# A change to a kernel

A Trainium2 kernel in raw Bass for eight cores. Each change is traced through the code before it is run; then its result is given, and at the end why.

## The inputs

From the reference program:

~~~python
kernel_name = 'mk_macaron_d1_jaxref_4096_70c49c'
~~~

The reference program's inputs, by name, type and shape, before any split over the cores:

~~~text
L0_attn_x: float32 [2, 4096, 4096]
L0_attn_Wq: float32 [4096, 4096]
L0_attn_Wk: float32 [128, 4096]
L0_attn_Wv: float32 [128, 4096]
L0_attn_Wo: float32 [4096, 4096]
L0_ffn_W_base: float32 [4096, 4096]
L0_ffn_b_base: float32 [4096]
L0_ffn_W_router: float32 [8, 4096]
L0_ffn_A: float32 [8, 16, 4096]
L0_ffn_B: float32 [8, 4096, 16]
~~~

## The kernel

This version passes the check below. Parts that the changes do not touch are left out, as marked.

~~~python
import numpy as np
import concourse.bass as bass
import concourse.mybir as mybir
from concourse.bass_utils import run_bass_kernel_spmd
from contextlib import ExitStack
F32 = mybir.dt.float32
BF16 = mybir.dt.bfloat16
AX = mybir.AxisListType
ALU = mybir.AluOpType
ACT = mybir.ActivationFunctionType
D = 4096
NC = 32
H = 32
# ... lines 14 to 20 left out
def resh(ap, shape):
    names = [chr(97 + i) for i in range(len(shape))]
    return ap.rearrange("p (" + " ".join(names) + ") -> p " + " ".join(names),
                        **{n: s for n, s in zip(names, shape)})
class Region:
    def __init__(self, t, off, words):
        self.t, self.off, self.end = t, off, off + words
    def f32(self, words, shape=None):
        o = self.off
        self.off += words
        assert self.off <= self.end, (self.off, self.end)
        ap = self.t[:, o:o + words]
        return resh(ap, shape) if shape else ap
# ... lines 34 to 41 left out
    def again(self):
        return Region(self.t, self.off, self.end - self.off)
def program(T):
# ... lines 45 to 57 left out
    cos_h = dt("cosx", [3, 128, 512])
    sin_h = dt("sinx", [3, 128, 512])
# ... lines 60 to 69 left out
    arena = E(nc.sbuf_tensor("arena", [128, AW], F32))
    PS = E(nc.psum_tensor("PS", [128, 4096], F32))
    bank = lambda b: PS[:, b * 512:(b + 1) * 512]
# ... lines 73 to 76 left out
    XCR = [root.sub(8192) for _ in range(3)]
    OR = root.sub(16384)
# ... lines 79 to 81 left out
    xc = [r.again().bf16(NC * 512, (NC, 512)) for r in XCR]
# ... lines 83 to 108 left out
    stats = [cst.f32(48, (8, 6)) for _ in range(2)]
    meanvar = [cst.f32(2) for _ in range(2)]
    std = [cst.f32(1) for _ in range(2)]
    rstd = [cst.f32(1) for _ in range(2)]
    o1 = OR.again()
    ring_r = o1.sub(4736)
    ring4 = [ring_r.again().f32(4096)[:, k * 1024:(k + 1) * 1024] for k in range(4)]
    ring4 += [KVR.again().f32(4096)[:, k * 1024:(k + 1) * 1024] for k in (2, 3)]
    w31 = KVR.again().bf16(NC * 128, (NC, 128))
# ... lines 118 to 120 left out
    last_x = [stg[1], accr.again().f32(2048)]
    f1 = dict(ar=f_ar, acc1=accr.f32(1536), acc2=accr.f32(1536))
    bbr = o1.sub(2048)
    f1["bb"] = bbr.again().bf16(D)
    csr = [bbr.f32(512) for _ in range(4)]
    hwr = o1.sub(768)
    f1["hw"] = hwr.bf16(EXT)
    tpr = o1.sub(2048)
    xnt.append(tpr.again().bf16(D))
# ... lines 130 to 135 stand in the diff
    vTb = [sqr.bf16(512) for _ in range(2)]
    cs_of = {2: tabh, 0: (csr[0], csr[1]), 1: (csr[2], csr[3])}
    OT = OR.again().bf16(2 * H * 512, (2, H, 512))
    x1r = XCR[1].again()
    x1r_ar = XCR[1].again()
    f2 = dict(ar=x1r.bf16(NC * 136, (NC, 136)), bb=x1r.bf16(D), hw=x1r.bf16(OWN), hwd=x1r.bf16(512))
    x1r.f32(128)
    f2["xs"] = [x1r.f32(512) for _ in range(6)]
    f2["tmp"] = f2["xs"][4:6]
    kv2 = KVR.again()
    sq2 = KVR.again().f32(3072)[:, 2048:3072]
    f2["sq2"] = sq2
    f2.update(acc1=kv2.f32(1024), acc2=kv2.f32(1024), sqs=[kv2.f32(512) for _ in range(2)],
              rh=kv2.f32(1024))
    FF = {"f1": f1, "wo": f2, "f2": f2}
    kvr = KVR.again()
    krb = kvr.bf16(EXT)
    vext = kvr.bf16(NKC * 130, (NKC, 130))
    tab = [[kvr.f32(512) for _ in range(2)] for _ in range(2)]
    tab = {0: tab[0], 1: tab[1], 2: tabh}
    att = XCR[2].again()
    sgb = [att.bf16(3072) for _ in range(2)]
    rt1 = [att.f32(512) for _ in range(2)]
    rt2 = [att.f32(512) for _ in range(2)]
    qrb = [att.bf16(512) for _ in range(2)]
    utm = [att.f32(128) for _ in range(4)]
    obf = [att.bf16(128) for _ in range(8)]
    usm = [att.f32(16) for _ in range(2)]
    x2v = XCR[2].again().f32(8192)
    x1v = XCR[1].again().f32(8192)
    xbuf = [KVR.again().f32(4096), x2v[:, 0:4096], x2v[:, 4096:8192], None,
            x1v[:, 0:4096], x1v[:, 4096:8192]]
    up0 = XCR[0].again().f32(8192)
    x2s = [up0[:, 4096 + k * 1024:4096 + (k + 1) * 1024] for k in range(4)]
    x2s += [x2v[:, k * 1024:(k + 1) * 1024] for k in range(8)]
    upo = OR.again().f32(8192)
    x2s += [upo[:, k * 1024:(k + 1) * 1024] for k in range(8)]
    xc3 = [xc[0], xc[2]]
    upr = OR.again()
    tkn = {"T4": upr.bf16(16 * 512, (16, 512))}
    wst = [stg[0], stg[1], upr.f32(2048), upr.f32(2048)]
    tkn["T3"] = upr.bf16(16 * 512, (16, 512))
    tkn["T2"] = upr.bf16(16 * 512, (16, 512))
# ... lines 179 to 209 left out
    S = {n: E(nc.semaphore("s_" + n)) for n in NAMES}
    C = {n: 0 for n in NAMES}
    def up(name, key, by=1):
        C[name] += by
        T[name, key] = C[name]
        return S[name], by
    def at(name, key):
        return S[name], T.get((name, key), 1)
    TK, TV, TQ, TO, TF = 32, 33, 34, 66, 98
# ... lines 219 to 255 left out
    NO = 11
# ... lines 257 to 261 left out
    ordero += [(2 + 2 * p + row, t) for p in range(NO) for row, t in OUTS]
# ... lines 263 to 266 left out
    EV = [("f1",) + p for p in order1] + [("wo",) + p for p in ordero] + [("f2",) + p for p in order2]
    EN = {key: n for n, key in enumerate(EV)}
    MM = [("f1",) + p for p in order1] + [("wo",) + p for p in ordero] + [("f2",) + p for p in prods2]
    MN = {key: n for n, key in enumerate(MM)}
# ... lines 271 to 278 left out
    def xbuf_of(n):
        return (n - 100) % 6 if 100 <= n < 160 else n % 4
    def xbuf_before(n):
        earlier = [m for m in range(n) if xbuf_of(m) == xbuf_of(n)]
        return earlier[-1] if earlier else None
    tile_last = {}
    for of in range(32):
        tile_last[of] = ("mk", ("f1", of, 2 if of < 28 else 1))
        if of < 2 or of >= 24:
            tile_last[TO + of] = ("mout", ("wo", of, 1))
        if of < 4:
            tile_last[TF + of] = ("mk", ("f2", of, 1))
    for of, j in ((21, 1), (22, 3), (23, 6)):
        tile_last[TO + of] = ("mp", ("o", NO - 1, j))
    tile_last[TK] = ("mkv", (1, 0))
    tile_last[TV] = ("mkv", (1, 1))
    for h in range(H):
        tile_last[TQ + h] = ("mq", 2 * h + 1)
    xslot = [4, 5, 1, 2, 0, 1, 2, 0, 1, 2, 0, 3]
# ... lines 298 to 317 stand in the diff
    x2_after, nx = [], 20
    for n in range(32):
        x2_after.append([])
        while nx < 32 and nx - 8 <= n:
            x2_after[n].append(nx)
            nx += 1
    x2_of = {}
    for n, (t, c) in enumerate(x2_seq):
# ... lines 326 to 328 left out
    NU = 2 * H
# ... lines 330 to 335 left out
    TOKS = ["B11", "B21", "T2", "T1", "T3", "B22", "T4"]
# ... lines 337 to 341 left out
    def slot_free(eng, p, name):
# ... lines 343 to 345 left out
        elif n == 0:
            eng.wait_ge(*at("c2p", 31))
        elif n == 1:
            eng.wait_ge(*at("ln", ("wo", 1)))
        elif n == 2:
            eng.wait_ge(*at("mstat", ("wo", 1, 2)))
        else:
            eng.wait_ge(*at("mk", ("f2", (n - 1) // 2, 1)))
    def oblock(p, name):
        return blocko[(7 * p + PRODS.index(name)) % 8]
    def oslot_free(eng, p, name):
# ... lines 357 to 360 left out
        elif n == 2:
            eng.wait_ge(*at("mav", (NU - 1, 3)))
            eng.wait_ge(*at("qadd", NU - 1))
        elif n < 4:
            eng.wait_ge(*at("mq", NU - 1))
        else:
            eng.wait_ge(*at("mout", ("wo", (n - 4) // 2, 1)))
    def on(p, i):
        return 100 + 4 * p + i
# ... lines 370 to 379 left out
    def sync(sy):
        def half(*key):
# ... lines 382 to 384 left out
            elif m >= 2:
                sy.wait_ge(*at("cast", m - 2))
            if key == (TO + 24, 0):
                sy.wait_ge(*at("s2v", ("o", NO - 1)))
                sy.wait_ge(*at("s3c", ("o", NO - 1)))
            if key == (TO + 24, 1):
                sy.wait_ge(*at("s4v", ("o", NO - 1)))
                sy.wait_ge(*at("a12", ("o", NO - 1)))
# ... lines 393 to 399 left out
        def piece(i):
            k = xslot[i]
            earlier = [j for j in range(i) if xslot[j] == k]
            if earlier:
                sy.wait_ge(*at("normed", earlier[-1]))
# ... lines 405 to 410 left out
        def residual(n):
            if n >= len(EV):
                return
            stage, of, t = EV[n]
            k, last = xbuf_of(n), xbuf_before(n)
# ... lines 416 to 423 stand in the diff
                        sy.wait_ge(*at("acc", ("a1", last)))
            if stage == "f2":
                m = EN["wo", of, t]
                sy.wait_ge(*at("st%d" % xbuf_of(m), m))
            src = {"f1": xr_h, "wo": x1h, "f2": x2h}[stage]
            sy.dma_start(out=FF[stage]["xs"][k], in_=src[t, of]).then_inc(*up("xs%d" % k, n, 16))
# ... lines 430 to 436 stand in the diff
                sy.wait_ge(*at("st%d" % (m % 4), m))
            if n < 8:
                sy.wait_ge(*at("keep", 1))
                sy.wait_ge(*at("hwcopy", ("f1", 2)))
                sy.wait_ge(*at("mturn", (10, 3)))
# ... lines 442 to 451 stand in the diff
        piece(2)
        come(1)
        half("wa", 0)
# ... lines 455 to 475 left out
        for n in range(4):
            residual(n)
# ... lines 478 to 483 left out
        for n in range(4, 7):
            residual(n)
        tile(3)
        for n in range(7, 13):
            residual(n)
        tile(4)
# ... lines 490 to 495 stand in the diff
                sy.dma_start(out=bbh, in_=f1["bb"]).then_inc(*up("keep", 1, 16))
            if of + 3 < 32:
                tile(of + 3)
            for t in range(3):
                residual(n)
                n += 1
                if of == 25:
                    for m in ((0, 1), (2, 3), (4, 5))[t]:
                        x1_load(m)
# ... lines 505 to 530 stand in the diff
        def oload(p, i):
            if p == 0 and i < 2:
                sy.wait_ge(*at("cast", HALF[(TO + 1, i)]))
            if p == 0 and i >= 2:
                sy.wait_ge(*at("mq", NU - 1))
            if p > 0 and i == 0:
                sy.wait_ge(*at("s2v", ("o", p - 1)))
                sy.wait_ge(*at("s3c", ("o", p - 1)))
            if p > 0 and i == 1:
                sy.wait_ge(*at("s4v", ("o", p - 1)))
                sy.wait_ge(*at("a12", ("o", p - 1)))
            if p > 0 and i == 2:
                sy.wait_ge(*at("s4v", ("o", p - 1)))
                sy.wait_ge(*at("s2c", ("o", p - 1)))
            if p > 0 and i == 3:
                sy.wait_ge(*at("s2v", ("o", p - 1)))
                sy.wait_ge(*at("a22", ("o", p - 1)))
            sy.dma_start(out=wsto[i], in_=wo_h[2 + 2 * p + i // 2][:, (i % 2) * 2048:(i % 2 + 1) * 2048]
                         ).then_inc(*up("wl%d" % i, ("o", p), 16))
        oload(0, 0)
        oload(0, 1)
        residual(96)
# ... lines 553 to 565 stand in the diff
            k = x2_slot[n]
            if n >= 20:
                sy.wait_ge(*at(c2(n - 8), n - 8))
            for of in (c, c + 1):
                m = EN["wo", of, t]
                sy.wait_ge(*at("st%d" % xbuf_of(m), m))
            if n < 12:
                sy.wait_ge(*at("mp", ("o", NO - 1, (4, 3, 6)[n // 4])))
            else:
                sy.wait_ge(*at("mout", ("wo", 31, 0)))
            sy.dma_start(out=resh(x2s[k], (2, 512)), in_=x2h[t, c:c + 2].rearrange("c p n -> p c n")
                         ).then_inc(*up("ry%d" % k, n, 16))
        def x2_loads_behind(first, count):
            for n in range(first, first + count):
                for m in x2_after[n]:
                    x2_load(m)
        for p in range(NO - 1):
# ... lines 583 to 589 stand in the diff
            residual(on(p + 1, 3))
        sy.wait_ge(*at("s4v", ("o", NO - 1)))
        sy.wait_ge(*at("s2c", ("o", NO - 1)))
        sy.wait_ge(*at("a22", ("o", NO - 1)))
        sy.wait_ge(*at("keep", 0))
        sy.dma_start(out=f2["ar"], in_=resh(arh, (NC, 136))).then_inc(*up("back", 0, 16))
        residual(144)
        residual(145)
        tile(TO + 25)
        residual(146)
        tile(TO + 26)
        residual(147)
        for of in range(24, 29):
            tile(TO + of + 3)
            if of == 24:
                sy.wait_ge(*at("mp", ("o", NO - 1, 5)))
                sy.dma_start(out=f2["bb"], in_=bbh).then_inc(*up("back", 1, 16))
            for t in range(2):
                residual(148 + 2 * (of - 24) + t)
            x2_load(2 * (of - 24))
            x2_load(2 * (of - 24) + 1)
        residual(158)
        residual(159)
# ... lines 613 to 615 left out
        for n in range(160, 164):
            residual(n)
# ... lines 618 to 640 left out
        def presidual(m):
# ... lines 642 to 644 left out
            elif m < 7:
                sy.wait_ge(*at("st%d" % (m - 3), 161 + m))
# ... lines 647 to 651 left out
        for n in range(164, 167):
            residual(n)
# ... lines 654 to 659 left out
        residual(167)
# ... lines 661 to 667 left out
    def gpsimd(q):
# ... lines 669 to 673 left out
        def store(stage, of, t, sums=True):
            n = EN[stage, of, t]
            f = FF[stage]
# ... lines 677 to 683 stand in the diff
                if (stage, t) in last_sum:
                    q.wait_ge(*at("acc", ("a2", last_sum[stage, t])))
                q.tensor_tensor(a1, a1, xs, ALU.add).then_inc(*up("acc", ("a1", n)))
                q.wait_ge(*at("sq", n))
                q.tensor_tensor(a2, a2, f["sqs"][n % 2], ALU.add).then_inc(*up("acc", ("a2", n)))
                last_sum[stage, t] = n
        for of, t in order1[:85]:
# ... lines 691 to 697 stand in the diff
                    q.wait_ge(*at("mk", ("f1", 31, t)))
# ... lines 699 to 724 stand in the diff
                q.wait_ge(*at("tables", (1, 1)))
            q.tensor_tensor(rt2[u % 2], rt2[u % 2], tab[u % 2][1], ALU.mult).then_inc(*up("qmul", u))
            q.wait_ge(*at("qmul", u))
# ... lines 728 to 733 left out
        for of, t in ordero[:58]:
            store("wo", of, t)
        def center2(first, count):
            for n in range(first, first + count):
                if n % 4 == 3:
                    t, c = x2_seq[n]
                    q.wait_ge(*at("ry%d" % x2_slot[n], n))
                    q.wait_ge(*at("meanback", ("wo", t)))
# ... lines 742 to 747 left out
                    q.tensor_tensor(xc3[t][:, c:c + 2, :], resh(x2s[x2_slot[n]], (2, 512)),
                                    f2["acc1"][:, tk(t)].unsqueeze(1).broadcast_to([128, 2, 512]),
                                    ALU.subtract).then_inc(*up("c2p", n))
        store("wo", 29, 0, False)
        store("wo", 30, 0, False)
        store("wo", 31, 0, False)
        center2(0, 3)
        store("wo", 29, 1, False)
        center2(3, 5)
        store("wo", 30, 1, False)
        center2(8, 5)
        store("wo", 31, 1, False)
        center2(13, 19)
        for of, t in order2:
            store("f2", of, t, False)
# ... lines 763 to 766 left out
        for n in range(164, 168):
            q.wait_ge(*at("st%d" % (n % 4), n))
        for m in range(4 * NP - 7, 4 * NP):
            q.wait_ge(*at("sp%d" % (m % 7), m))
    def scalar(a):
        def cast(*key, parts=1, behind=None):
# ... lines 773 to 781 left out
            src, dst = resh(stg[m % 2], (16, 128)), half_dst(key)
# ... lines 783 to 785 left out
            a.activation(dst[:, 16 - n:16, :], src[:, 16 - n:16, :], ACT.Copy).then_inc(*up("cast", m))
# ... lines 787 to 792 left out
        def turned(i):
            t, p = i // 4, i % 4
            for g in range(4):
                a.wait_ge(*at("mturn", (i, g)))
                a.activation(xc[t][:, 8 * g:8 * g + 8, p * 128:(p + 1) * 128],
                             resh(bankh(6 + g % 2)[:, 0:1024], (8, 128)), ACT.Copy).then_inc(*up("turned", (i, g)))
# ... lines 799 to 810 left out
        def sq(stage, of, t):
# ... lines 812 to 821 left out
            a.activation(f["sqs"][n % 2], f["xs"][xbuf_of(n)], ACT.Square).then_inc(*up("sq", n))
        def late(stage, of, t):
# ... lines 824 to 833 left out
            a.activation(s[:, 512:1024], f["xs"][xbuf_of(n)], ACT.Square).then_inc(*up("sq", n))
        def stat(stage, t, mb):
# ... lines 836 to 838 left out
            a.activation(f["acc2"][:, tk(t)], bank(mb), ACT.Square).then_inc(*up("meanback", (stage, t)))
# ... lines 840 to 889 left out
        for of, t in order1[2:6]:
# ... lines 891 to 894 left out
        for of, t in order1[6:9]:
            sq("f1", of, t)
        tile(4)
        for of in range(3, 28):
# ... lines 899 to 937 left out
        stat("f1", 1, 6)
        rs1(2)
        rs1(0)
# ... lines 941 to 946 stand in the diff
        def ocopy(u):
            a.wait_ge(*at("mtr", u))
            if u == 0:
                a.wait_ge(*at("vdone", 1))
# ... lines 951 to 957 stand in the diff
            if u >= 2:
                a.wait_ge(*at("mav", (u - 2, 3)))
            a.activation(sgb[u % 2][:, k * 512:(k + 1) * 512], bank(sc_bank(u, k)), ACT.Sigmoid,
# ... lines 961 to 967 left out
        for u in range(NU):
            qshift(u)
            if u < NU - 1:
                cast(TQ + 2 + u // 2, u % 2, parts=2)
            else:
                cast(TO + 1, 1, parts=2)
# ... lines 974 to 977 left out
        def ocast(p, name, i, summed=None):
            oslot_free(a, p, name)
            a.wait_ge(*(at("wl%d" % i, ("o", p)) if summed is None else at(summed, ("o", p))))
            a.activation(oblock(p, name), resh(wsto[i], (16, 128)), ACT.Copy).then_inc(*up(name, ("o", p)))
        ocast(0, "a11", 0)
        ocast(0, "a12", 1)
        ocopy(NU - 2)
        ocopy(NU - 1)
# ... lines 986 to 992 left out
        for p in range(NO):
            more = p + 1 < NO
# ... lines 995 to 997 left out
            else:
                tile(TO + 24)
            sq(*EV[on(p, 0)])
# ... lines 1001 to 1012 left out
        for of in range(24, 29):
# ... lines 1014 to 1051 left out
        def first_cast(p, name, i):
            slot_free(a, p, name)
            a.wait_ge(*at("wl%d" % i, p))
            a.activation(wblock(p, name), resh(wst[i], (16, 128)), ACT.Copy).then_inc(*up(name, p))
        def sum_cast(p, name, i, summed):
            slot_free(a, p, name)
            a.wait_ge(*at(summed, p))
            a.activation(wblock(p, name), resh(wst[i], (16, 128)), ACT.Copy).then_inc(*up(name, p))
# ... lines 1060 to 1087 left out
    def vector(v):
# ... lines 1089 to 1103 left out
        def normalise(i):
# ... lines 1105 to 1108 left out
            if i >= 2:
                v.wait_ge(*at("mturn", (i - 2, 3)))
# ... lines 1111 to 1119 left out
        def gating(stage, t):
# ... lines 1121 to 1132 left out
            if stage == "f1":
                v.tensor_tensor(dm, m1, m2, ALU.subtract).then_inc(*up("dmul", (stage, t)))
# ... lines 1135 to 1155 left out
        def evac(stage, of, t):
            key = (stage, of, t)
            n = EN[key]
            f = FF[stage]
            xs = f["xs"][xbuf_of(n)]
            b = bank(bank_of(key))
            v.wait_ge(*at("mout", key))
            v.wait_ge(*at("xs%d" % xbuf_of(n), n))
            if stage == "wo":
                v.tensor_tensor(xs, b, xs, ALU.add).then_inc(*up("evac", n))
            elif stage == "f1":
                v.scalar_tensor_tensor(xs, b, bh[:, of:of + 1], xs, ALU.add, ALU.add).then_inc(*up("evac", n))
            else:
                if of == 0:
                    v.wait_ge(*at("rs1", ("wo", t)))
                v.tensor_tensor(b, b, f["rh"][:, tk(t)], ALU.mult)
                v.drain()
                v.scalar_tensor_tensor(xs, b, bh[:, of:of + 1], xs, ALU.add, ALU.add).then_inc(*up("evac", n))
        def varback(stage, t, sb):
            a2 = FF[stage]["acc2"][:, tk(t)]
            v.wait_ge(*at("meanback", (stage, t)))
            v.tensor_tensor(a2, bank(sb), a2, ALU.subtract).then_inc(*up("varback", (stage, t)))
# ... lines 1178 to 1199 left out
        for of, t in order1[2:6]:
# ... lines 1201 to 1203 left out
        for of, t in order1[6:9]:
            evac("f1", of, t)
        for of in range(3, 28):
            for t in range(3):
# ... lines 1208 to 1214 stand in the diff
                        v.wait_ge(*at("meanback", ("f1", t)))
                        v.wait_ge(*at("mk", ("f1", 31, t)))
# ... lines 1217 to 1241 stand in the diff
            v.wait_ge(*at("cs%d" % t, 1))
            v.wait_ge(*at("rs1", t))
            v.tensor_tensor(tab[t][0], cs_of[t][0], a2, ALU.mult)
            v.tensor_tensor(tab[t][1], cs_of[t][1], a2, ALU.mult).then_inc(*up("tables", (t, 1)))
            v.drain()
        def rotate(src, tb, r1, r2):
            v.tensor_tensor(r1, src, tb[0], ALU.mult)
            v.tensor_tensor(r2[0:64], src[64:128], tb[1][0:64], ALU.mult)
            return v.tensor_tensor(r2[64:128], src[0:64], tb[1][64:128], ALU.mult)
# ... lines 1251 to 1258 stand in the diff
        def values(t):
            j = t % 2
            v.wait_ge(*at("mkv", (t, 1)))
# ... lines 1262 to 1267 left out
        def values_back(t):
            sl = slice(t * 4, t * 4 + 4)
            v.wait_ge(*at("mvt", t))
# ... lines 1271 to 1279 stand in the diff
        center1(32, 4)
        tables(0)
        keys(0)
        tables(1)
        center1(36, 4)
# ... lines 1285 to 1291 stand in the diff
        values_back(1)
        def rope(u):
            j = u % 2
# ... lines 1295 to 1298 left out
        def combine(u, p):
# ... lines 1300 to 1304 left out
            v.reduce_sum(resh(sm[:, 0:4], (2, 2)), win, axis=AX.X)
# ... lines 1306 to 1310 left out
            v.tensor_tensor(sm[:, 12:14], resh(sm[:, 8:12], (2, 2))[:, :, 0], resh(sm[:, 8:12], (2, 2))[:, :, 1],
# ... lines 1312 to 1325 left out
        def osum(name, x, y, op, lo, hi):
            for c in range(lo, hi - 4, 4):
                v.tensor_tensor(tko[name][:, c:c + 4, :], tko[x][:, c:c + 4, :], tko[y][:, c:c + 4, :], op)
            v.tensor_tensor(tko[name][:, hi - 4:hi, :], tko[x][:, hi - 4:hi, :], tko[y][:, hi - 4:hi, :],
                            op).then_inc(*up("tsum", ("o", name, hi)))
        for u in range(NU + 2):
            if u < NU:
# ... lines 1333 to 1335 left out
            if 1 <= u <= NU:
                combine(u - 1, 0)
            if u == NU - 2:
                v.wait_ge(*at("ocopy", 55))
                osum("T3", "B22", "B12", ALU.subtract, 0, 12)
            if u == NU - 1:
                osum("T2", "T3", "B11", ALU.add, 0, 12)
        v.wait_ge(*at("mav", (NU - 1, 3)))
        v.memset(f2["acc1"], 0.0)
        v.memset(f2["acc2"], 0.0).then_inc(*up("acczero", "wo"))
        def os3(p):
            v.wait_ge(*at("a11", ("o", p)))
            v.wait_ge(*at("wl2", ("o", p)))
            v.tensor_tensor(wsto[0], wsto[0], wsto[2], ALU.subtract).then_inc(*up("s3v", ("o", p)))
        def os1(p):
            oslot_free(v, p, "s1v")
            v.wait_ge(*at("wl2", ("o", p)))
            v.wait_ge(*at("wl3", ("o", p)))
            v.tensor_tensor(oblock(p, "s1v"), resh(wsto[2], (16, 128)), resh(wsto[3], (16, 128)),
                            ALU.add).then_inc(*up("s1v", ("o", p)))
        def os2(p):
            v.wait_ge(*at("s3v", ("o", p)))
            v.wait_ge(*at("s1v", ("o", p)))
            v.tensor_tensor(wsto[2], wsto[3], wsto[0], ALU.subtract).then_inc(*up("s2v", ("o", p)))
        def os4(p):
            oslot_free(v, p, "s4v")
            v.wait_ge(*at("wl1", ("o", p)))
            v.wait_ge(*at("s2v", ("o", p)))
            v.tensor_tensor(oblock(p, "s4v"), resh(wsto[1], (16, 128)), resh(wsto[2], (16, 128)),
                            ALU.subtract).then_inc(*up("s4v", ("o", p)))
        def oadd(p, j, b, i):
            k = xbuf_of(on(p, i))
            v.wait_ge(*at("mp", ("o", p, j)))
            v.wait_ge(*at("xs%d" % k, on(p, i)))
            return v.tensor_tensor(f2["xs"][k], b, f2["xs"][k], ALU.add)
        def opair(p):
# ... lines 1372 to 1379 stand in the diff
                os3(p + 1)
            oadd(p, 2, pb, 2).then_inc(*up("oe3", p))
            if more:
                os1(p + 1)
            oadd(p, 3, qb, 1).then_inc(*up("oe4", p))
            if more:
                os2(p + 1)
            v.wait_ge(*at("oe4", p))
            oadd(p, 4, pb, 1).then_inc(*up("evac", on(p, 1)))
            if more:
                os4(p + 1)
# ... lines 1391 to 1400 stand in the diff
        osum("T2", "T3", "B11", ALU.add, 12, 16)
        os2(0)
# ... lines 1403 to 1412 stand in the diff
        def center2(first, count):
            for n in range(first, first + count):
                if n % 4 != 3:
                    t, c = x2_seq[n]
                    v.wait_ge(*at("ry%d" % x2_slot[n], n))
                    if n % 16 == 0:
                        v.wait_ge(*at("meanback", ("wo", t)))
# ... lines 1420 to 1423 left out
                    v.tensor_tensor(xc3[t][:, c:c + 2, :], resh(x2s[x2_slot[n]], (2, 512)),
                                    bank(MB2[t][0]).unsqueeze(1).broadcast_to([128, 2, 512]),
                                    ALU.subtract).then_inc(*up("c2v", n))
# ... lines 1427 to 1444 left out
        for of in range(3):
# ... lines 1446 to 1453 left out
        def s3(p):
            v.wait_ge(*at("a11", p))
            v.wait_ge(*at("wl2", p))
            v.tensor_tensor(wst[0], wst[0], wst[2], ALU.subtract).then_inc(*up("s3v", p))
# ... lines 1458 to 1463 left out
        def s2(p):
            v.wait_ge(*at("s3v", p))
            v.wait_ge(*at("s1v", p))
            v.tensor_tensor(wst[2], wst[3], wst[0], ALU.subtract).then_inc(*up("s2v", p))
        def s4(p):
# ... lines 1469 to 1471 left out
            v.tensor_tensor(wblock(p, "s4v"), resh(wst[1], (16, 128)), resh(wst[2], (16, 128)),
                            ALU.subtract).then_inc(*up("s4v", p))
        def pair_out(p, o, src, add, dst, done):
# ... lines 1475 to 1485 left out
            v.scalar_tensor_tensor(x, dst, bh[:, of:of + 1], x, ALU.add, ALU.add).then_inc(*up(done, p))
# ... lines 1487 to 1508 left out
        for of, t in order2[3:7]:
            evac("f2", of, t)
        v.wait_ge(*at("hwcopy", ("f2", 1)))
        v.tensor_tensor(f2["hwd"], f2["hw"][:, 0:512], f2["hw"][:, 512:1024],
                        ALU.subtract).then_inc(*up("hwd", 0))
        tsum("T4", "B21", "T2", ALU.subtract)
        evac("f2", 3, 1)
        v.wait_ge(*at("mk", ("f2", 3, 1)))
# ... lines 1517 to 1531 left out
    def tensor(t_):
# ... lines 1533 to 1538 left out
        def turn(i, g):
# ... lines 1540 to 1551 left out
            pe.transpose(b[:, 896:1024], x[:, (8 * g + 7) * 128:(8 * g + 8) * 128],
                         idb).then_inc(*up("mturn", (i, g)))
        def lowrank(stage, xct, t, p):
            b, o = 4 + p // 2, (p % 2) * 256
            dst = bank(b)[:, o:o + 136]
# ... lines 1557 to 1576 left out
            pe.matmul(dst, xct[:, 31, cols], ar[:, 31, :], start=False, stop=True).then_inc(*up("mlow", (stage, t, p)))
# ... lines 1578 to 1591 left out
        def products(key, xct, k, between=None, stop=False, last=True):
            w = wtile(k)
            b = bank(bank_of(key))
            prior = before_in_bank(key)
            if prior is not None:
                pe.wait_ge(*at("evac", EN[prior]))
            for c in range(NC):
                weights(k, c)
                mm = pe.matmul(b, w[:, c, :], xct[:, c, :], start=(c == 0), stop=(stop and c == NC - 1))
                if c == NC - 1:
                    mm.then_inc(*up("mout" if stop else "mk", key))
                if between is not None:
                    between(c)
        def bias(key):
# ... lines 1606 to 1611 left out
            pe.matmul(bank(bank_of(key)), f["bb"][:, of * 128:(of + 1) * 128], f["hw"][:, tk(t)], start=False,
                      stop=True).then_inc(*up("mout", key))
        def stat(stage, t, n, mb, sb):
            f = FF[stage]
            if n == 0:
                last = EN[stage, 28, t]
                pe.wait_ge(*at("acc", ("a2", last)))
# ... lines 1619 to 1637 left out
        def group0(of, t, between=None):
# ... lines 1639 to 1646 left out
        lowrank("f1", xc[0], 0, 3)
# ... lines 1648 to 1666 left out
        for of in range(3):
# ... lines 1668 to 1672 left out
        for of in (1, 2):
            group0(of, 2)
            bias(("f1", of, 2))
        for of in range(3, 28):
            for t in range(3):
                products(("f1", of, t), xc[t], of)
                bias(("f1", of, t))
        def stat1(t, n):
            def between(c):
                if c == 18:
                    if n == 0 and t == 2:
                        pe.wait_ge(*at("turned", (11, 3)))
                        pe.wait_ge(*at("hwcopy", ("f1", 2)))
                        pe.wait_ge(*at("hwt", ("f1", 2)))
                    stat("f1", t, n, *MB[t])
# ... lines 1688 to 1694 stand in the diff
            products(("f1", of, t), xc[t], of, between)
            bias(("f1", of, t))
        group1(28, 2)
# ... lines 1698 to 1708 left out
        def keyval(t, which, between=None):
# ... lines 1710 to 1712 left out
            if (t, which) == (2, 0):
                pe.wait_ge(*at("evac", EN["f1", 28, 1]))
            if (t, which) == (2, 1):
                pe.wait_ge(*at("evac", EN["f1", 29, 1]))
            if (t, which) == (0, 0):
                pe.wait_ge(*at("evac", EN["f1", 30, 1]))
            if (t, which) == (0, 1):
                pe.wait_ge(*at("evac", EN["f1", 31, 1]))
            if (t, which) == (1, 0):
                pe.wait_ge(*at("varback", ("f1", 1)))
            for c in range(NC):
                if c % 2 == 0:
                    n = x1_of[(t, c)]
                    pe.wait_ge(*at(c1(n), n))
                weights(k, c)
                mm = pe.matmul(bank(b), w[:, c, :], xc[t][:, c, :], start=(c == 0), stop=(c == NC - 1))
                if c == NC - 1:
                    mm.then_inc(*up("mkv", (t, which)))
                if between is not None:
                    between(c)
# ... lines 1733 to 1740 stand in the diff
                pe.wait_ge(*at("vdone", 0))
            for p in range(3):
                pe.transpose(bankh(7)[:, p * 128:(p + 1) * 128], vTb[t % 2][:, p * 128:(p + 1) * 128], idb)
            pe.transpose(bankh(7)[:, 384:512], vTb[t % 2][:, 384:512], idb).then_inc(*up("mvt", t))
        def stat12(c):
            if c == 10:
                stat("f1", 1, 1, *MB[1])
            if c == 18:
                stat("f1", 1, 2, *MB[1])
# ... lines 1750 to 1754 left out
        def queries(u, between=None):
# ... lines 1756 to 1762 left out
            for c in range(NC):
                if h == 0 and c % 2 == 0:
                    n = x1_of[(hf, c)]
                    pe.wait_ge(*at(c1(n), n))
                weights(TQ + h, c)
                mm = pe.matmul(bank(u % 2), w[:, c, :], xc[hf][:, c, :], start=(c == 0), stop=(c == NC - 1))
# ... lines 1769 to 1772 left out
        def score(u, k):
# ... lines 1774 to 1782 left out
            for i, j in enumerate(js):
# ... lines 1784 to 1803 left out
        def otrans(u):
            pe.wait_ge(*at("comb", (u, 3)))
            if u > 0:
                pe.wait_ge(*at("ocopy", u - 1))
            for p in range(3):
                pe.transpose(bankh(7)[:, p * 128:(p + 1) * 128], obf[(u % 2) * 4 + p], idb)
            pe.transpose(bankh(7)[:, 384:512], obf[(u % 2) * 4 + 3], idb).then_inc(*up("mtr", u))
        def attend(u):
            def between(c):
                if u >= 1 and c in AV_AT:
                    weigh(u - 1, AV_AT[c])
                if u >= 2 and c == 17:
                    otrans(u - 2)
                if u < NU and c in SC_AT:
# ... lines 1818 to 1831 left out
        for u in range(1, NU - 1):
            queries(u + 1, attend(u))
        def first(t, u, between):
# ... lines 1835 to 1837 left out
            w = wtile(TO)
            for c in range(NC):
                if c < 31:
                    weights(TO, c)
                    pe.matmul(bank(t), w[:, c, :], OT[:, t, c, :], start=(c == 0), stop=False)
                between(c)
        def last_head(t):
            pe.wait_ge(*at("ocopy", NU - 2 + t))
            pe.matmul(bank(t), wtile(TO)[:, 31, :], OT[:, t, 31, :], start=False,
                      stop=True).then_inc(*up("mout", ("wo", 0, t)))
# ... lines 1848 to 1854 stand in the diff
                    if n == 0 and t == 0:
                        pe.wait_ge(*at("sig", (NU - 1, 5)))
                        pe.wait_ge(*at("comb", (NU - 1, 3)))
                    stat("wo", t, n, *MB2[t])
# ... lines 1859 to 1865 stand in the diff
            w, x = oblock(p, PRODS[j]), tko[TOKS[j]]
            pe.wait_ge(*at(PRODS[j], ("o", p)))
            again = not start
            for c in range(15):
                pe.matmul(b, w[:, c, :], x[:, c, :], start=(start and c == 0), stop=False, skip_group_check=again)
            pe.matmul(b, w[:, 15, :], x[:, 15, :], start=False, stop=True,
                      skip_group_check=again).then_inc(*up("mp", ("o", p, j)))
        for p in range(NO):
            pb, rb, qb = bank((p + 1) % 2), bank(2), bank(3)
            pe.wait_ge(*at("evac", on(p - 2, 3) if p >= 2 else EN["wo", 0, 1 - p]))
            oproduct(p, 0, pb, True)
            pe.wait_ge(*at("evac", on(p - 1, 0) if p > 0 else EN["wo", 1, 0]))
            oproduct(p, 1, rb, True)
            pe.wait_ge(*at("oe1", p))
            if p == 0:
                pe.wait_ge(*at("tsum", ("o", "T2", 16)))
            oproduct(p, 2, pb, False)
            pe.wait_ge(*at("evac", on(p - 1, 2) if p > 0 else EN["wo", 1, 1]))
            if p == 0:
                pe.wait_ge(*at("tsum", ("o", "T1", 16)))
            oproduct(p, 3, qb, True)
            pe.wait_ge(*at("oe3", p))
            oproduct(p, 4, pb, False)
            pe.wait_ge(*at("oe4", p))
            oproduct(p, 5, qb, False)
            pe.wait_ge(*at("evac", on(p, 1)))
            if p == 0:
                pe.wait_ge(*at("tsum", ("o", "T4", 16)))
            oproduct(p, 6, pb, False)
        for of in range(24, 29):
            for t in range(2):
                products(("wo", of, t), OT[:, t], TO + of, stop=True)
        products(("wo", 29, 0), OT[:, 0], TO + 29, stop=True)
        products(("wo", 30, 0), OT[:, 0], TO + 30, stat2(0, 0), stop=True)
        products(("wo", 31, 0), OT[:, 0], TO + 31, stat2(0, 1), stop=True)
        products(("wo", 29, 1), OT[:, 1], TO + 29, stat2(0, 2), stop=True)
        products(("wo", 30, 1), OT[:, 1], TO + 30, stat2(1, 0), stop=True)
        products(("wo", 31, 1), OT[:, 1], TO + 31, stat2(1, 1), stop=True)
# ... lines 1904 to 1912 left out
        def group2(of, t, between=None):
# ... lines 1914 to 1922 left out
        for of in range(3):
# ... lines 1924 to 1932 left out
        for of in range(3):
# ... lines 1934 to 1936 left out
        def product(p, j, b, start, low=None):
            w, x = wblock(p, PRODS[j]), tkn[TOKS[j]]
            pe.wait_ge(*at(PRODS[j], p))
            again = not start
# ... lines 1941 to 1949 left out
        for p in range(NP):
            pb, rb, qb = bank(p % 2), bank(2), bank(3)
            if p < 2:
                pe.wait_ge(*at("evac", EN["f2", 1 + p, 1]))
# ... lines 1954 to 1956 left out
            pe.wait_ge(*(at("evac", EN["f2", 3, 0]) if p == 0 else at("o11", p - 1)))
            product(p, 1, rb, True, (0, hw0))
            pe.wait_ge(*at("m1c", p))
            if p == 0:
                pe.wait_ge(*at("tsum", "T2"))
            product(p, 2, pb, False)
            pe.wait_ge(*(at("evac", EN["f2", 3, 1]) if p == 0 else at("o12", p - 1)))
            if p == 0:
                pe.wait_ge(*at("tsum", "T1"))
# ... lines 1966 to 2000 left out
def kernel(L0_attn_x, L0_attn_Wq, L0_attn_Wk, L0_attn_Wv, L0_attn_Wo,
           L0_ffn_W_base, L0_ffn_b_base, L0_ffn_W_router, L0_ffn_A, L0_ffn_B):
    x = np.asarray(L0_attn_x, np.float32)
    B, S, _ = x.shape
# ... lines 2005 to 2009 left out
        wo=_tiles(f(L0_attn_Wo)),
# ... lines 2011 to 2021 left out
    for c in range(8):
# ... lines 2023 to 2029 left out
        xs = xe[perm]
# ... lines 2031 to 2063 left out
~~~

## The check

Each version is built for the chip and then run in the instruction-level simulator with its race detector on. The run must end, and the outputs must be finite and agree with the reference within bounds. A version can fail by a data race, a semaphore race, a deadlock, NaN or inf, wrong values, a read of memory that it has not written, or a refusal by the build. The simulator fills memory that was never written with NaN and refuses most reads of bytes that still belong to an earlier tile.

## Change 1, to the kernel above

~~~diff
--- before.py
+++ after.py
@@ -130,6 +130,7 @@
     tabh = [tpr.f32(512) for _ in range(2)]
     f1["tmp"] = [tpr.f32(512) for _ in range(2)]
     xsr = o1.sub(2048)
+    ring4 += [xsr.again().f32(2048)[:, k * 1024:(k + 1) * 1024] for k in range(2)]
     f1["xs"] = [xsr.f32(512) for _ in range(4)]
     sqr = o1.sub(1024)
     f1["sqs"] = [sqr.again().f32(1024)[:, k * 512:(k + 1) * 512] for k in range(2)]
@@ -298,20 +299,16 @@
     def xhalf(i, n):
         return last_x[n] if i == 11 else xbuf[xslot[i]][:, n * 2048:(n + 1) * 2048]
     x1_seq = [(t, c) for t in (2, 0, 1) for c in range(0, NC, 2)]
-    x1_slot = [n % 6 if n < 32 else n % 4 for n in range(48)]
+    x1_held = {n: (t, i) for n, (t, c) in enumerate(x1_seq) for i in range(2) if c == 28 + 2 * i}
+    x1_read = [n for n in range(48) if n not in x1_held]
+    x1_slot = {n: i % 6 if i < 28 else (0, 1, 2, 3, 6, 7)[(i - 28) % 6] for i, n in enumerate(x1_read)}
     def x1_before(n):
-        earlier = [m for m in range(n) if x1_slot[m] == x1_slot[n]]
+        earlier = [m for m in x1_read if m < n and x1_slot[m] == x1_slot[n]]
         return earlier[-1] if earlier else None
-    x1_after, nx = [], 6
-    for n in range(48):
-        x1_after.append([])
-        while nx < 48 and x1_before(nx) <= n:
-            x1_after[n].append(nx)
-            nx += 1
     x1_of = {}
     for n, (t, c) in enumerate(x1_seq):
         x1_of[(t, c)] = x1_of[(t, c + 1)] = n
-    c1 = lambda n: "c1p" if n % 4 == 3 else "c1v"
+    c1 = lambda n: "c1p" if n % 4 == 3 and n not in x1_held else "c1v"
     MB = {2: (6, 4), 0: (7, 5), 1: (6, 4)}
     x2_seq = [(t, c) for t in range(2) for c in range(0, NC, 2)]
     x2_slot = [n if n < 12 else 12 + (n - 12) % 8 for n in range(32)]
@@ -416,8 +413,11 @@
             if stage == "wo" and (n - 96 < 4 or last is None):
                 sy.wait_ge(*at("mq", NU - 1))
             elif last is not None:
-                sy.wait_ge(*at("st%d" % k, last))
-                before, before_of, _ = EV[last]
+                before, before_of, before_t = EV[last]
+                if before == "f1" and before_of >= 28:
+                    sy.wait_ge(*at("c1v", x1_of[(before_t, before_of)]))
+                if before != "f1" or before_of < 28 or before_t != 2:
+                    sy.wait_ge(*at("st%d" % k, last))
                 if before != "f2":
                     sy.wait_ge(*at("sq", last))
                     if before_of < 29:
@@ -430,7 +430,12 @@
         def x1_load(n):
             t, c = x1_seq[n]
             k = x1_slot[n]
-            if n >= 6:
+            if n in (36, 37):
+                sy.wait_ge(*at("c1v", 46 + n - 36))
+                for of in (28 + 2 * (n - 36), 29 + 2 * (n - 36)):
+                    m = EN["f1", of, 1]
+                    sy.wait_ge(*at("st%d" % (m % 4), m))
+            elif n >= 6:
                 sy.wait_ge(*at(c1(x1_before(n)), x1_before(n)))
             for of in (c, c + 1):
                 m = EN["f1", of, t]
@@ -442,10 +447,12 @@
                 sy.wait_ge(*at("normed", 11))
             sy.dma_start(out=resh(ring4[k], (2, 512)), in_=x1h[t, c:c + 2].rearrange("c p n -> p c n")
                          ).then_inc(*up("rg%d" % k, n, 16))
-        def x1_loads_behind(first, count):
-            for n in range(first, first + count):
-                for m in x1_after[n]:
-                    x1_load(m)
+        def x1_loads(first, last):
+            for n in x1_read[first:last]:
+                x1_load(n)
+        def table(t):
+            sy.dma_start(out=cs_of[t][0], in_=cos_h[t]).then_inc(*up("cs%d" % t, 0, 16))
+            sy.dma_start(out=cs_of[t][1], in_=sin_h[t]).then_inc(*up("cs%d" % t, 1, 16))
         piece(0)
         piece(1)
         come(0)
@@ -490,6 +497,9 @@
         tile(5)
         n = 13
         for of in range(3, 29):
+            if of == 12:
+                sy.wait_ge(*at("mturn", (11, 3)))
+                table(2)
             if of == 10:
                 sy.wait_ge(*at("cast", HALF[("bs", 1)]))
                 sy.dma_start(out=resh(arh, (NC, 136)), in_=f1["ar"]).then_inc(*up("keep", 0, 16))
@@ -505,26 +515,16 @@
         def residual1(n):
             if n < 96:
                 residual(n)
-        def table(t):
-            sy.dma_start(out=cs_of[t][0], in_=cos_h[t]).then_inc(*up("cs%d" % t, 0, 16))
-            sy.dma_start(out=cs_of[t][1], in_=sin_h[t]).then_inc(*up("cs%d" % t, 1, 16))
         residual1(91)
-        x1_loads_behind(0, 3)
-        residual1(92)
-        x1_loads_behind(3, 4)
-        residual1(93)
-        x1_loads_behind(7, 5)
-        residual1(94)
-        x1_loads_behind(12, 4)
-        residual1(95)
-        x1_loads_behind(16, 7)
-        table(2)
-        x1_loads_behind(23, 4)
+        x1_loads(6, 20)
+        for n in range(92, 96):
+            residual1(n)
+        x1_loads(20, 24)
         sy.wait_ge(*at("mk", ("f1", 31, 1)))
         table(0)
-        x1_loads_behind(27, 4)
+        x1_loads(24, 28)
         table(1)
-        x1_loads_behind(31, 17)
+        x1_loads(28, 42)
         for u in range(NU - 1):
             half(TQ + 2 + u // 2, u % 2)
         half(TO + 1, 1)
@@ -553,13 +553,14 @@
         residual(97)
         oload(0, 2)
         oload(0, 3)
-        for n in range(98, 102):
+        for n in range(98, 101):
             residual(n)
         oload(1, 0)
-        oload(1, 1)
-        oload(1, 2)
+        residual(101)
         residual(102)
         oload(1, 3)
+        oload(1, 2)
+        oload(1, 1)
         residual(103)
         def x2_load(n):
             t, c = x2_seq[n]
@@ -583,7 +584,7 @@
             for i in range(3):
                 residual(on(p + 1, i))
             if p + 2 < NO:
-                for i in range(4):
+                for i in (0, 2, 1, 3):
                     oload(p + 2, i)
             else:
                 tile(TO + 24)
@@ -677,7 +678,8 @@
             xs = f["xs"][xbuf_of(n)]
             dst = {"f1": x1h, "wo": x2h, "f2": out_h}[stage]
             q.wait_ge(*at("evac", n))
-            q.dma_start(out=dst[t, of], in_=xs).then_inc(*up("st%d" % xbuf_of(n), n, 16))
+            if (stage, of, t) != ("f1", 28, 2):
+                q.dma_start(out=dst[t, of], in_=xs).then_inc(*up("st%d" % xbuf_of(n), n, 16))
             if sums:
                 a1 = f["acc1"][:, tk(t)]
                 a2 = f["acc2"][:, tk(t)]
@@ -691,7 +693,7 @@
             store("f1", of, t)
         def center1(first, count):
             for n in range(first, first + count):
-                if n % 4 == 3:
+                if c1(n) == "c1p":
                     t, c = x1_seq[n]
                     q.wait_ge(*at("rg%d" % x1_slot[n], n))
                     q.wait_ge(*at("meanback", ("f1", t)))
@@ -699,26 +701,23 @@
                     q.tensor_tensor(xc[t][:, c:c + 2, :], resh(ring4[x1_slot[n]], (2, 512)),
                                     f1["acc1"][:, tk(t)].unsqueeze(1).broadcast_to([128, 2, 512]),
                                     ALU.subtract).then_inc(*up("c1p", n))
-        store("f1", 29, 2, False)
-        store("f1", 30, 2, False)
-        store("f1", 31, 2, False)
         center1(0, 2)
         store("f1", 28, 0)
         center1(2, 5)
         store("f1", 29, 0, False)
         center1(7, 4)
         store("f1", 30, 0, False)
-        center1(11, 4)
+        center1(11, 3)
         store("f1", 31, 0, False)
-        center1(15, 1)
+        center1(16, 5)
         store("f1", 28, 1)
-        center1(16, 3)
+        center1(21, 3)
         store("f1", 29, 1, False)
-        center1(19, 4)
+        center1(24, 4)
         store("f1", 30, 1, False)
-        center1(23, 4)
+        center1(28, 2)
         store("f1", 31, 1, False)
-        center1(27, 21)
+        center1(32, 14)
         for u in range(NU):
             q.wait_ge(*at("qshift", u))
             if u == 0:
@@ -941,6 +940,7 @@
         rs1(1)
         cast(TQ, 0)
         cast(TQ, 1)
+        a.wait_ge(*at("c1v", 41))
         fetch(TQ + 1, 0)
         fetch(TQ + 1, 1)
         tile(TQ + 1)
@@ -951,7 +951,7 @@
                 for of, t in ((28, 1), (29, 1), (30, 1), (31, 1)):
                     n = EN["f1", of, t]
                     a.wait_ge(*at("st%d" % (n % 4), n))
-                a.wait_ge(*at("c1p", 47))
+                a.wait_ge(*at("c1p", 43))
             a.activation(OT[:, u % 2, u // 2, :], bankh(7)[:, 0:512], ACT.Copy).then_inc(*up("ocopy", u))
         def sigmoid(u, k):
             a.wait_ge(*at("msc", (u, k)))
@@ -1208,7 +1208,7 @@
                 evac("f1", of, t)
         def center1(first, count):
             for n in range(first, first + count):
-                if n % 4 != 3:
+                if n in x1_read and c1(n) == "c1v":
                     t, c = x1_seq[n]
                     v.wait_ge(*at("rg%d" % x1_slot[n], n))
                     if n % 16 == 0:
@@ -1217,25 +1217,35 @@
                     v.tensor_tensor(xc[t][:, c:c + 2, :], resh(ring4[x1_slot[n]], (2, 512)),
                                     bank(MB[t][0]).unsqueeze(1).broadcast_to([128, 2, 512]),
                                     ALU.subtract).then_inc(*up("c1v", n))
+        def center_held(t):
+            v.wait_ge(*at("meanback", ("f1", t)))
+            v.wait_ge(*at("mk", ("f1", 31, t)))
+            for i in range(2):
+                c = 28 + 2 * i
+                v.tensor_tensor(xc[t][:, c:c + 2, :], resh(ring4[6 + i], (2, 512)),
+                                bank(MB[t][0]).unsqueeze(1).broadcast_to([128, 2, 512]),
+                                ALU.subtract).then_inc(*up("c1v", x1_of[(t, c)]))
         for of in range(28, 32):
             evac("f1", of, 2)
         varback("f1", 2, 4)
+        center_held(2)
         center1(0, 2)
         evac("f1", 28, 0)
         center1(2, 5)
         evac("f1", 29, 0)
         center1(7, 4)
         evac("f1", 30, 0)
-        center1(11, 4)
+        center1(11, 3)
         evac("f1", 31, 0)
-        center1(15, 1)
         varback("f1", 0, 5)
+        center_held(0)
+        center1(16, 5)
         evac("f1", 28, 1)
-        center1(16, 3)
+        center1(21, 3)
         evac("f1", 29, 1)
-        center1(19, 4)
+        center1(24, 4)
         evac("f1", 30, 1)
-        center1(23, 4)
+        center1(28, 2)
         evac("f1", 31, 1)
         def tables(t):
             a2 = f1["acc2"][:, tk(t)]
@@ -1251,8 +1261,8 @@
         def keys(t):
             v.wait_ge(*at("mkv", (t, 0)))
             if t == 2:
-                v.wait_ge(*at("c1v", 30))
-                v.wait_ge(*at("c1p", 31))
+                v.wait_ge(*at("c1v", 29))
+                v.wait_ge(*at("c1p", 27))
             rotate(bank(kv_bank[t][0]), tab[t], f1["tmp"][0], f1["tmp"][1]).then_inc(*up("kvhalf", (t, 0)))
             v.drain()
             v.tensor_tensor(krb[:, tk(t)], f1["tmp"][0], f1["tmp"][1], ALU.add).then_inc(*up("krope", t))
@@ -1271,9 +1281,8 @@
             v.tensor_tensor(vext[:, sl, 0:128], resh(bankh(7)[:, 0:512], (4, 128)),
                             vmb[:, sl].unsqueeze(2).broadcast_to([128, 4, 128]), ALU.mult)
             v.tensor_copy(vext[:, sl, 128:129], vmb[:, sl].unsqueeze(2)).then_inc(*up("vdone", t))
-        center1(27, 2)
         varback("f1", 1, 4)
-        center1(29, 3)
+        center_held(1)
         tables(2)
         keys(2)
         values(2)
@@ -1285,7 +1294,7 @@
         v.memset(vext[:, :, 129:130], 0.0)
         values_back(2)
         values(0)
-        center1(40, 8)
+        center1(40, 6)
         keys(1)
         values_back(0)
         values(1)
@@ -1372,8 +1381,6 @@
             pb, rb, qb = bank((p + 1) % 2), bank(2), bank(3)
             more = p + 1 < NO
             oadd(p, 0, pb, 0).then_inc(*up("oe1", p))
-            if p == 0:
-                osum("T4", "B21", "T2", ALU.subtract, 0, 16)
             v.wait_ge(*at("oe1", p))
             oadd(p, 1, rb, 0).then_inc(*up("evac", on(p, 0)))
             if more:
@@ -1391,10 +1398,31 @@
             v.wait_ge(*at("oe3", p))
             oadd(p, 5, qb, 2).then_inc(*up("evac", on(p, 2)))
             oadd(p, 6, pb, 3).then_inc(*up("evac", on(p, 3)))
+        def opair0():
+            osum("T1", "B12", "B11", ALU.subtract, 0, 8)
+            oadd(0, 0, bank(1), 0).then_inc(*up("oe1", 0))
+            evac("wo", 1, 1)
+            osum("T1", "B12", "B11", ALU.subtract, 8, 16)
+            v.wait_ge(*at("oe1", 0))
+            oadd(0, 1, bank(2), 0).then_inc(*up("evac", on(0, 0)))
+            os4(0)
+            oadd(0, 2, bank(1), 2).then_inc(*up("oe3", 0))
+            osum("T4", "B21", "T2", ALU.subtract, 0, 8)
+            oadd(0, 3, bank(3), 1).then_inc(*up("oe4", 0))
+            osum("T4", "B21", "T2", ALU.subtract, 8, 16)
+            v.wait_ge(*at("oe4", 0))
+            oadd(0, 4, bank(1), 1).then_inc(*up("evac", on(0, 1)))
+            os3(1)
+            os1(1)
+            v.wait_ge(*at("oe3", 0))
+            oadd(0, 5, bank(3), 2).then_inc(*up("evac", on(0, 2)))
+            os2(1)
+            oadd(0, 6, bank(1), 3).then_inc(*up("evac", on(0, 3)))
+            os4(1)
         evac("wo", 0, 0)
         os3(0)
+        os1(0)
         evac("wo", 0, 1)
-        os1(0)
         v.wait_ge(*at("ocopy", NU - 1))
         osum("T3", "B22", "B12", ALU.subtract, 12, 16)
         v.drain()
@@ -1403,10 +1431,8 @@
         evac("wo", 1, 0)
         v.wait_ge(*at("mtr", NU - 1))
         v.wait_ge(*at("qadd", NU - 1))
-        osum("T1", "B12", "B11", ALU.subtract, 0, 16)
-        os4(0)
-        evac("wo", 1, 1)
-        for p in range(NO):
+        opair0()
+        for p in range(1, NO):
             opair(p)
         for of, t in ordero[48:58]:
             evac("wo", of, t)
@@ -1688,7 +1714,7 @@
             return between
         def stat11(c):
             if c == 18:
-                pe.wait_ge(*at("c1v", 14))
+                pe.wait_ge(*at("c1v", 13))
                 pe.wait_ge(*at("varback", ("f1", 2)))
                 stat("f1", 1, 0, *MB[1])
         def group1(of, t, between=None):
@@ -1733,8 +1759,8 @@
         def vtrans(t):
             pe.wait_ge(*at("vmul", t))
             if t == 2:
-                pe.wait_ge(*at("c1v", 30))
-                pe.wait_ge(*at("c1p", 31))
+                pe.wait_ge(*at("c1v", 29))
+                pe.wait_ge(*at("c1p", 27))
             if t == 0:
                 pe.wait_ge(*at("vdone", 2))
             if t == 1:
@@ -1848,7 +1874,9 @@
         first(0, NU - 1, attend(NU - 1))
         first(1, NU, attend(NU))
         last_head(0)
-        otrans(NU - 1)
+        def last_turn(c):
+            if c == 15:
+                otrans(NU - 1)
         def stat2(t, n):
             def between(c):
                 if c == 18:
@@ -1859,7 +1887,7 @@
             return between
         for t in range(2):
             pe.wait_ge(*at("sig", (NU - 1, 3 + t)))
-            products(("wo", 1, t), OT[:, t], TO + 1, stop=True)
+            products(("wo", 1, t), OT[:, t], TO + 1, last_turn if t == 0 else None, stop=True)
             if t == 0:
                 last_head(1)
         def oproduct(p, j, b, start):
~~~

### Trace

1. Hunks in order.
- `ring4` gains slots 6 and 7 over `xsr`, which is also `f1["xs"]`.
- `x1_held` names n=14, 15, 30, 31, 46, 47. `x1_read` holds the other 42, `x1_slot` becomes a dict, and `c1` sends held chunks to `c1v`.
- `residual` adds `c1v` waits and drops `st` for the t=2 tail. `x1_load` treats n=36, 37 specially.
- Sync: `table(2)` moves to `of == 12`, and the x1 loads and residuals 92..95 are reordered.
- `oload(1,*)` and `oload(p+2,*)` are reordered.
- `store` skips the DMA of (28,2), and three t=2 stores go.
- `center1` counts change on Pool and Vector; `center_held` is new.
- ACT waits on `c1v` 41 before `fetch(TQ + 1, ...)`.
- `opair0` replaces the first `opair`; `os1(0)` moves up.
- PE: waits become `c1v` 13, `c1v` 29 and `c1p` 27, and `otrans(NU-1)` moves into the product of ("wo",1,0).

2. Held layout. `order1[:85]` ends with (28,2), so (28..31,2) are events 84..87, t=0 has 88..91 and t=1 has 92..95. Buffer n%4 puts of=28, 29 in xs[0], xs[1], which are words 0..1023 of `xsr`, i.e. `ring4[6]`; 30, 31 form `ring4[7]`. `resh(..., (2, 512))` matches c, c+1. The operands are SBUF fp32 plus one PSUM bank, the same form as `center1`.

3. Does `center_held` read Vector's own fresh writes unprotected? It waits on `meanback`, whose statistics need the squares taken after each evac, so a semaphore chain crosses ACT and PE and back. The overwrite of `xc[t]` waits on `mk` (31,t), PE's last read. Closed.

4. Reuse of xs. `residual(88)` has last=84: it waits on `c1v` 14, `sq` 84 and `acc` a1 84. No store of 84 exists, so skipping `st0` is right. 89 waits on `c1v` 14, and 90, 91 on `c1v` 15. 92..95 wait on `c1v` 30, 30, 31, 31 and on `st` of 88..91. Is x1h[2, 28..31] needed later? "wo" residuals use t = 0, 1 only, and no x1 load reads held chunks. Closed.

5. Slots. i<28 gives i%6; n=16 is i=14, slot 2, predecessor n=8. n=25 is i=23, slot 5. n=32 is i=28, slot 0, predecessor 26; 35 takes slot 3 after 29. 36 and 37 take slots 6 and 7; 38..41 take 0..3; 42, 43 take 6, 7 after 36, 37; 44, 45 take 0, 1. Load 36 waits on `c1v` 46 and the stores of 92, 93; load 37 on `c1v` 47 and those of 94, 95. The square and sum readers precede `meanback` of t=1, which precedes those increments.

6. Does the sync queue deadlock? At of=28 `tile(31)` is issued before `residual(88)`, and residuals 85..87 before that, so PE and Vector can reach `center_held(2)`. `x1_loads(6, 20)` covers n=6..13 and 16..21; the deepest wait is n=21 on 13. Vector centres 13 after evacs 88, 89, 90, whose residuals are issued. Then 92 needs `center_held(0)`, after evac 91 and the t=0 statistics; the bank predecessors there are events already evacuated. 95 needs store 91, and Pool reaches it after centring 3, 7, 11. Loads 22..25 wait on 16..19, centred before evac 92. Loads 26..29 wait on 20..23; Vector and Pool pass evac 92 to reach 21..23, and residual 92 is issued. 32..35 wait on 26..29, and 36 on `center_held(1)`, which needs evac 95 and PE statistics. No cycle shows.

7. Counts. Vector centring runs 0-1, 2-6, 7-10, 11-13, 16-20, 21-23, 24-27, 28-29, then 32-35, 36-39, 40-45. Pool does 3, 7, 11, 19, 23, 27, 35, 39, 43. Each of 48 is centred once, held ones included. `c1p` 43 is Pool's last, agreeing with `ocopy`; Vector's 45 precedes `vdone` 1.

8. PSUM. Bank 6 holds the t=2 mean: its last Vector reader is n=13, the held ones being earlier, so `c1v` 13 guards `stat11`. Bank 7 holds the t=0 mean: the last Vector reader is 29, after 30 and 31 in queue order, so `c1v` 29 guards `vtrans(2)`. For bank 6 with t=1, `keyval(1,0)` waits on every t=1 chunk before PE goes further. Table memory over ring slots 4 and 5: their last users are 24 and 25 on Vector and 19 on Pool, all covered by the waits in `keys(2)`.

9. `table(2)` writes `tabh`, the first half of the `tpr` used by the second `xnt`. The wait on `mturn` (11,3) is the last transpose, and PE has done it before of=3 at t=2. `tables(2)` waits on the full count of both DMAs. Closed.

10. The ACT wait on `c1v` 41: could Vector before 41 need later ACT work? It passes tables, keys 2 and 0, values 2 and 0, and `values_back(2)`. `rs1` and `cast(TQ, ...)` precede the wait in ACT order. The casts of TK and TV are in lines left out, though PE needs them before TQ. No cycle in the printed lines.

11. `otrans(NU-1)` at c=15 writes bank 7 while the other group accumulates in another bank. It still precedes `last_head(1)`, which waits on `ocopy` NU-1. `last_head(0)` has already waited on `ocopy` NU-2. Closed.

12. `opair0`. Banks 1, 2, 3 and the j/i pairs equal `opair(0)`. PE product 2 needs `oe1` and T2; product 3 needs the evac of (1,1) and T1 to 16, both issued before Vector waits on mp 2. Product 5 needs `s4v` 0, issued by `os4(0)` before that too. T4 to 16 comes before the wait on mp 4, ahead of product 6. Repeated updates of an xs buffer wait on oe1, oe4 or oe3. `os2(1)` waits on `s3v` and `s1v`; `os4(1)` on `s2v`. All increments of `opair(0)` are present.

13. `oload(1,3)` waits on `s2v` 0 and `a22` 0, covering the readers of `wsto[3]`: `os1(0)` and `os2(0)` precede `s2v` on Vector. `oload(1,2)` and `oload(1,1)` need `s4v` 0, which needs residual 100, issued earlier. Vector then needs 102 and 101, issued before `oload(1,3)`. 103 waits on event 99, evacuated before `os4(0)`; Vector needs 103 only at its last add. `os3(1)` needs `wl2` of p=1, whose waits are met by then. In the later order 0, 2, 1, 3, load 2 waits on `s4v` and `s2c` of p-1, steps of the round before. The ACT order of squares 96..99 is in lines left out; the loop starts with `sq(*EV[on(p, 0)])`, so they should come before it.

14. New semaphore names `rg6` and `rg7` come from `up("rg%d" % k, ...)`. NAMES is in lines 179 to 209, left out and unchanged, so whether it holds them cannot be shown here. It is an unseen line, not a finding.

15. Weighing. No fault follows from the printed lines. The riskiest new access is load 36 or 37 into `ring4[6]`/`ring4[7]` over held residual buffers; the wait on `c1v` 46 or 47 plus the stores' `st` closes it. The remaining risks are the unseen name list and the unseen ACT order. The forecast is that the version passes.

Verdict before the run: it passes the check (chance of passing: 79 in 100).

### Result

The version failed with a data race.

~~~text
RaceCondition: Single-core race (core 0)
WRITE(arena) without proper synchronization with prior op READ(arena) which is PE instruction #3968, but this WRITE is only synchronized with PE instructions through #3967. The current op is SDMA packets on HWDGE queue of SP (qSPDynamicHW) engines 0,1,2,3,4,5,6,7,8,9,10,11,12,13,14,15 (#223 on engine 0).
Prior Instruction I-15158 :  PE Matmult out=[dt.float32@PS_set+1536:[[4096, 128], [1, 512]]] in=[dt.bfloat16@arena_set+72352:[[113568, 128], [1, 512]], dt.bfloat16@arena_set+71712:[[113568, 128], [1, 128]]] start_tensor_calc=False stop_tensor_calc=True tile_size=(128, 128) tile_position=(0, 0)  update:S[s_mout]++1
Current Instruction I-742 :  SP DMACopy out=[dt.float32@arena_set+35408:[[56784, 128], [1, 512]]] in=[dt.float32@sinx_set+65536:[[512, 128], [1, 512]]] queue=qSPDynamicHW mode=Copy oob_is_err=True cce_op=AluOpType.bypass single_packet=False ant_dge_precooked=True  update:S[s_cs1]+=16
~~~

## Trying a fix

The current operation, SP's I-742 on `s_cs1`, is the sine load of `table(1)`: 512 words at 35408, bf16 elements 70816 to 71839. The prior one is PE #3968, updating `s_mout`; it reads 128 elements at 71712. `csr[3]` is the last quarter of `bbr`, so `f1["bb"]` starts at 67744 and 71712 is column 31*128: the bias of ("f1", 31, 1). The wait on `mk` (31,1) covers only #3967. Formerly load 32 stood before `table(1)` and waited on `c1v` 30, behind `evac("f1", 31, 1)` and its `mout`. Now `x1_loads(24, 28)` waits only up to chunk 23. A repair must supply that bias's own `mout` before `table(1)`. `csr[0]` and `csr[1]` hold only the columns of of=0..15, so `table(0)` is covered, and `table(2)` lies outside `bb`.

~~~diff
--- before.py
+++ after.py
@@ -524,4 +524,5 @@
         table(0)
         x1_loads(24, 28)
+        sy.wait_ge(*at("mout", ("f1", 31, 1)))
         table(1)
         x1_loads(28, 42)
~~~

The `mout` of (31,1) is raised by the very matmul named, and PE order puts every earlier PE reader of `f1["bb"]` before it, so both loads of `table(1)` are ordered behind them. The bias follows the product that SP already waits for; its own waits are in left-out lines and likely met by then, so a deadlock is unlikely. The larger risk is a second fault later on, in the reused slots 6 and 7 or in `opair0`, which this run had not reached. Chance of passing: 77 in 100.

The patched version passed the check.

The run confirms that the bias's own `mout` closes the race and that the new wait does not deadlock, which rested on left-out lines; nothing was run on a chip. The patch cures the fault. It holds SP until the bias is done, and both loads of `table(1)` with it, though `csr[2]` holds only columns of of=16..23. The rest of the change stays, `opair0` and slots 6 and 7 included, proven only together.

## Why change 1 failed

The rule, from code and message: a DMA that overwrites bytes which another engine's compute instructions read must wait for the last reader's own increment, or for one that is ordered after it. `mk` counts the last product, which does not read `f1["bb"]`; the bias that follows it does. The bias's own `mout` is therefore not the only possible repair, as the "must" of the try has it: a wait on the `evac` of (31, 1), which Vector raises after waiting on that `mout`, would order the write too. Before the change the wait on `c1v` 30, inherited from load 32, was such a later increment.

On a chip the order is equally missing, and the Trainium skill's overview calls unsynchronised access a real hazard; whether four loads and DMA latency would hide it is not run.

The trace in hindsight. No step visited the destination of `table(0)` or `table(1)`. Step 9 followed only `table(2)`. Step 8 treated "Table memory over ring slots 4 and 5" and looked at `tab`, not at `csr`, the buffers the DMAs fill. Step 6 even found "Loads 26..29 wait on 20..23", but used it only for deadlock and did not ask what the old wait on centring 30 had ordered.

The printed lines `f1["bb"] = bbr.again().bf16(D)` and `csr = [bbr.f32(512) for _ in range(4)]` show the overlap, and `bias` reads `f["bb"][:, of * 128:(of + 1) * 128]`. Step 15's "No fault follows from the printed lines" was therefore false. It looked for the risk in loads 36 and 37, which the patch left as they were, while the fault lay in the sine load of `table(1)`. The name doubt of step 14 is settled: the patched version passed.

To carry over. When a change reorders loads on a DMA queue, list for each later DMA on that queue which waits it used to inherit from the loads before it, and check that the waits which remain, its own or inherited, still cover every earlier access to its destination, here the read by the bias matmul and not only the product before it.
